# Graph layer: masked multi-head attention, feed-forward block, two layer norms

A Trainium2 kernel in raw Bass, and a series of changes to it. Each change is traced through the code, then its result is given.

The first of three stages projects 512-token blocks in pairs: the tensor engine transposes and multiplies, the scalar engine copies out the high parts of keys and queries, the vector engine writes the low parts and the values, and the sync engine stores the parts to DRAM. The second stage walks over units, one head of one 128-row tile each, with eight key chunks per unit (`CHUNKS` is 8, the count that the four-deep rings, the branch at `c == 6` and the SBUF size allow). In each step the tensor engine scores unit `u`, transposes the exponentials of unit `u - 2` and accumulates context for earlier units, while the vector engine masks, takes maxima and normalises and the scalar engine exponentiates and stores rows. The third stage applies the output projection, the layer norms and the feed-forward block. Within a stage only counting semaphores order the engines; loops use register indices, with the first steps unrolled so that waits on buffers not yet used are left out.

## The inputs

The reference program's inputs, by name, type and shape:

~~~text
x: float32 [4096, 256]
adj: int32 [4096, 4096]
L0_gnn_Wq: float32 [256, 256]
L0_gnn_bq: float32 [256]
L0_gnn_Wk: float32 [256, 256]
L0_gnn_bk: float32 [256]
L0_gnn_Wv: float32 [256, 256]
L0_gnn_bv: float32 [256]
L0_gnn_Wo: float32 [256, 256]
L0_gnn_bo: float32 [256]
L0_gnn_W1: float32 [1024, 256]
L0_gnn_b1: float32 [1024]
L0_gnn_W2: float32 [256, 1024]
L0_gnn_b2: float32 [256]
L0_gnn_ln1_g: float32 [256]
L0_gnn_ln1_b: float32 [256]
L0_gnn_ln2_g: float32 [256]
L0_gnn_ln2_b: float32 [256]
~~~

## The kernel

This version passes the check below. Parts that the changes do not touch are left out, as marked.

~~~python
import concourse.bass as bass
from concourse import mybir
from contextlib import ExitStack
def build_gnn_layer(nc, x, adj, Wq, bq, Wk, bk, Wv, bv, Wo, bo, W1, b1, W2, b2,
                    ln1_g, ln1_b, ln2_g, ln2_b, out):
    fp32, fp32r, bf16, i32 = (mybir.dt.float32, mybir.dt.float32r, mybir.dt.bfloat16, mybir.dt.int32)
    ALU, ACT, AX = mybir.AluOpType, mybir.ActivationFunctionType, mybir.AxisListType
    ds = bass.ds
    N, D = x.shape
    FF = W1.shape[0]
    P = 128
    BANK = 512
    HEADS, DK = 8, 32
    GROUP = P // DK
    GROUPS = HEADS // GROUP
    HALVES = 4
    KB = D // P
    FB = FF // P
    TILES = N // P
    SUB = BANK // P
    BLOCKS = N // BANK
    SCALE = float(DK) ** -0.5
    MASKED = -1.0e9 / SCALE
    LOWEST = -3.0e38
    EPS = 1e-5
    k_halves = nc.dram_tensor("k_halves", (HALVES, D, N), fp32, kind="Internal").ap()
    q_halves = nc.dram_tensor("q_halves", (HALVES, D, N), fp32, kind="Internal").ap()
    ctx_dram = nc.dram_tensor("ctx_rows", (N, D), fp32, kind="Internal").ap()
    def expected(eng):
        register = eng.alloc_register()
        eng.reg_mov(register, 0)
        return register
    def wait_then_add(eng, semaphore, register, step):
        eng.wait_ge(semaphore, register)
        eng.reg_alu(register, register, step, ALU.add)
    def allocators(stack):
        def sb(name, shape, dt=fp32):
            return stack.enter_context(nc.sbuf_tensor(name, shape, dt))
        def bank(name):
            return stack.enter_context(nc.psum_tensor(name, [P, BANK], fp32))
        def sem(name):
            return stack.enter_context(nc.semaphore(name))
        return sb, bank, sem
    def token_block(a, b):
        return a[ds(b * BANK, BANK), :].rearrange("(s p) d -> p s d", p=P)
    whole = ExitStack()
    with whole:
# ... lines 48 to 50 left out
        with ExitStack() as stage:
# ... lines 52 to 80 left out
            PAIRS = BLOCKS // 2
            STORES = 4 * HALVES
            def pairwise(eng, pair):
                pair(0)
                with eng.Fori(1, PAIRS) as i:
                    pair(i)
            def wait_reused(eng, semaphore, value):
                if not isinstance(value, int) or value > 0:
                    eng.wait_ge(semaphore, value)
            block = stage.enter_context(nc.Block())
            @block.gpsimd
            def _(pool):
                nc.gpsimd.memset(ident[:, :], 0.0).then_inc(ident_zeroed, 1)
                pool.wait_ge(ident_zeroed, 1)
                nc.gpsimd.affine_select(out=ident[:, :], in_=ident[:, :], compare_op=ALU.not_equal,
                                        fill=1.0, base=0, pattern=[[-1, P]],
                                        channel_multiplier=1).then_inc(ident_ready, 1)
            @block.sync
            def _(sp):
                for rows, w in zip(w_rows, (Wk, Wq, Wv)):
                    sp.dma_start(rows[:, :, :], w.rearrange("(f p) d -> p f d", p=P)).then_inc(w_in, 16)
                with nc.allow_non_contiguous_dma(reason="two columns of biases"):
                    sp.dma_start(bias_k[:, :], bk.rearrange("(f p) -> p f", p=P)).then_inc(bias_in, 16)
                    sp.dma_start(bias_q[:, :], bq.rearrange("(f p) -> p f", p=P)).then_inc(bias_in, 16)
                for s in range(2):
                    sp.dma_start(bias_v[:, s, :], bv.partition_broadcast(P)).then_inc(bias_in, 16)
                high_next, low_next = expected(sp), expected(sp)
                def pair(i):
                    first = isinstance(i, int)
                    for par in range(2):
                        wait_reused(sp, x_turned, 4 * i + 2 * par - 2 if not first else 0)
                        sp.dma_start(x_rows[par][:, :, :], token_block(x, 2 * i + par)).then_inc(x_in[par], 16)
                    for par in range(2):
                        cols = ds((2 * i + par) * BANK, BANK)
                        for o in range(4):
                            n = 8 * i + 4 * par + o
                            dst = (k_halves, q_halves)[o // KB]
                            rows = slice((o % KB) * P, (o % KB + 1) * P)
                            high_at = ((0, 2), (0, 1))[o // KB]
                            low_at = ((1, 3), (2, 3))[o // KB]
                            if first:
                                sp.wait_ge(high_ready, n + 1)
                            elif o == 0:
                                wait_then_add(sp, high_ready, high_next, 1)
                            else:
                                sp.wait_ge(high_ready, high_next)
                            for r in high_at:
                                sp.dma_start(dst[r, rows, cols],
                                             high[par][o][:, :].bitcast(fp32)).then_inc(halves_stored[par], 16)
                            if first:
                                sp.wait_ge(low_ready, n + 1)
                            else:
                                if o > 0:
                                    sp.reg_alu(high_next, high_next, 1, ALU.add)
                                sp.wait_ge(low_ready, low_next)
                            for r in low_at:
                                sp.dma_start(dst[r, rows, cols],
                                             low[par][o][:, :].bitcast(fp32)).then_inc(halves_stored[par], 16)
                            if not first:
                                sp.reg_alu(low_next, low_next, 1, ALU.add)
                pair(0)
                sp.reg_mov(high_next, 9)
                sp.reg_mov(low_next, 9)
                with sp.Fori(1, PAIRS) as i:
                    pair(i)
                for par in range(2):
                    sp.wait_ge(halves_stored[par], PAIRS * STORES * 16)
            @block.tensor
            def _(pe):
                pe.wait_ge(ident_ready, 1)
                pe.wait_ge(w_in, 48)
                for w in range(3):
                    if w == 2:
                        pe.wait_ge(w_copied, 1)
                    for c in range(KB):
                        for f in range(KB):
                            last = nc.tensor.transpose(w_ps[w % 2][:, c * D + f * P:c * D + (f + 1) * P],
                                                       w_rows[w][:, f, c * P:(c + 1) * P], ident[:, :])
                    last.then_inc(w_turned, 1)
                pe.wait_ge(w_copied, 3)
                def pair(i):
                    for par in range(2):
                        pe.wait_ge(x_in[par], 16 * i + 16)
                        wait_reused(pe, x_copied, 4 * i + 2 * par)
                        for c in range(KB):
                            for s in range(SUB):
                                last = nc.tensor.transpose(x_ps[c][:, s * P:(s + 1) * P],
                                                           x_rows[par][:, s, c * P:(c + 1) * P], ident[:, :])
                            last.then_inc(x_turned, 1)
                        pe.wait_ge(x_copied, 4 * i + 2 * par + 2)
                        for o in range(4):
                            w, f = o // KB, o % KB
                            n = 8 * i + 4 * par + o
                            wait_reused(pe, low_ready, n - 1)
                            for c in range(KB):
                                last = nc.tensor.matmul(qk_ps[o % 2][:, :], w_cols[w][:, c, f * P:(f + 1) * P],
                                                        x_cols[par][:, c, :], start=(c == 0), stop=(c == KB - 1))
                            last.then_inc(qk_done, 1)
                        for k in range(2):
                            wait_reused(pe, v_ready, 4 * i + 2 * par)
                            for s in range(2):
                                for c in range(KB):
                                    last = nc.tensor.matmul(
                                        v_ps[k][:, s * D:(s + 1) * D],
                                        x_cols[par][:, c, (2 * k + s) * P:(2 * k + s + 1) * P],
                                        w_cols[2][:, c, :], start=(c == 0), stop=(c == KB - 1))
                            last.then_inc(v_done, 1)
                pairwise(pe, pair)
            @block.scalar
            def _(act):
                for w in range(3):
                    act.wait_ge(w_turned, w + 1)
                    nc.scalar.activation(w_cols[w][:, :, :].rearrange("p c n -> p (c n)"), w_ps[w % 2][:, :],
                                         ACT.Copy).then_inc(w_copied, 1)
                act.wait_ge(bias_in, 64)
                def pair(i):
                    for par in range(2):
                        wait_reused(act, v_done, 4 * i + 2 * par - 2)
                        for c in range(KB):
                            act.wait_ge(x_turned, 4 * i + 2 * par + c + 1)
                            nc.scalar.activation(x_cols[par][:, c, :], x_ps[c][:, :], ACT.Copy).then_inc(x_copied, 1)
                        wait_reused(act, halves_stored[par], 16 * STORES * i)
                        for o in range(4):
                            bias = (bias_k, bias_q)[o // KB]
                            act.wait_ge(qk_done, 8 * i + 4 * par + o + 1)
                            nc.scalar.activation(high[par][o][:, :], qk_ps[o % 2][:, :], ACT.Identity,
                                                 bias=bias[:, o % KB:o % KB + 1]).then_inc(high_ready, 1)
                pairwise(act, pair)
            @block.vector
            def _(dve):
                dve.wait_ge(bias_in, 64)
                def pair(i):
                    for par in range(2):
                        wait_reused(dve, halves_stored[par], 16 * STORES * i)
                        for o in range(4):
                            bias = (bias_k, bias_q)[o // KB]
                            dve.wait_ge(high_ready, 8 * i + 4 * par + o + 1)
                            nc.vector.scalar_tensor_tensor(
                                out=low[par][o][:, :], in0=qk_ps[o % 2][:, :], scalar=bias[:, o % KB:o % KB + 1],
                                in1=high[par][o][:, :].bitcast(fp32), op0=ALU.add,
                                op1=ALU.subtract).then_inc(low_ready, 1)
                        for k in range(2):
                            dve.wait_ge(v_done, 4 * i + 2 * par + k + 1)
                            nc.vector.tensor_tensor(
                                v_sb[:, ds((2 * i + par) * SUB + 2 * k, 2), :],
                                v_ps[k][:, :].rearrange("p (s n) -> p s n", s=2), bias_v[:, :, :],
                                ALU.add).then_inc(v_ready, 1)
                pairwise(dve, pair)
        with ExitStack() as stage:
            sb, bank, sem = allocators(stage)
            CHUNKS = N // BANK
            CONV = 1024
            CONVS = N // CONV
            SCORES, TURNS = 2, 4
            UNITS = TILES * HEADS
            STEPS = 8
            k_stack = [sb(f"k_stack{h}", [P, N], fp32r) for h in range(GROUP)]
            q_stack = [sb(f"q_stack{i}", [P, GROUP, P], fp32r) for i in range(2)]
            exps = [sb(f"exps{i}", [P, N]) for i in range(4)]
# ... lines 240 to 247 left out
            neg_max = sb("neg_max", [P, 4])
            half_sums = sb("half_sums", [P, 4, 2])
            row_sum = sb("row_sum", [P, 4])
            inv_sum = sb("inv_sum", [P, 4])
            fold = sb("fold", [P, DK])
            ctx_cols = sb("ctx_cols", [P, P])
            ctx_rows = [sb(f"ctx_rows{i}", [P, P]) for i in range(2)]
            score_ps = [bank(f"score_ps{i}") for i in range(SCORES)]
            turn_ps = [bank(f"turn_ps{i}") for i in range(TURNS)]
            ctx_ps = bank("ctx_ps")
            fold_ps = bank("fold_ps")
            k_in = [sem(f"k_in{h}") for h in range(GROUP)]
            q_in = [sem(f"q_in{i}") for i in range(2)]
            adj_in = [sem(f"adj_in{i}") for i in range(2)]
            diag_in = sem("diag_in")
            adj_used = sem("adj_used")
            diag_step = sem("diag_step")
            mask_ready = sem("mask_ready")
            scored = sem("scored")
            masked = sem("masked")
# ... lines 268 to 272 left out
            dve_copied = sem("dve_copied")
            weighed = sem("weighed")
            ctx_copied = sem("ctx_copied")
            folded = sem("folded")
            sum_found = sem("sum_found")
            inv_ready = sem("inv_ready")
            normed = sem("normed")
            ctx_stored = [sem(f"ctx_stored{i}") for i in range(2)]
            fold_made = sem("fold_made")
            DVE_GROUPS = (0, 4)
            ACT_GROUPS = tuple(c for c in range(CHUNKS) if c not in DVE_GROUPS)
            def wait_copied(eng, unit, c):
                if c in DVE_GROUPS:
                    eng.wait_ge(dve_copied, len(DVE_GROUPS) * unit + DVE_GROUPS.index(c) + 1)
                else:
                    eng.wait_ge(act_copied, len(ACT_GROUPS) * unit + ACT_GROUPS.index(c) + 1)
            def every_step(eng, step, ahead_of_loop=None):
                for u in range(2):
                    step(u, u, u)
                half = UNITS // GROUPS
                for g in range(GROUPS):
                    first = 2 if g == 0 else g * half + 2
                    for u in range(first, first + STEPS - 2 if g == 0 else first + 6):
                        step(u, u % STEPS, u)
                    start = g * half + STEPS
                    if ahead_of_loop:
                        ahead_of_loop(start)
                    with eng.Fori(0, (half - STEPS) // STEPS) as i:
                        for j in range(STEPS):
                            step(start + STEPS * i + j, j, None)
                    if g < GROUPS - 1:
                        for u in range((g + 1) * half, (g + 1) * half + 2):
                            step(u, u % STEPS, u)
                for u in range(UNITS, UNITS + 4):
                    step(u, u % STEPS, u)
            def has(u, lag):
                return not isinstance(u, int) or 0 <= u - lag < UNITS
            def group_of(n, lag):
                return 0 if n - lag < UNITS // GROUPS else 1
            block = stage.enter_context(nc.Block())
            @block.sync
            def _(sp):
                def load_k(g):
                    for h in range(GROUP):
                        if g:
                            sp.wait_ge(scored, CHUNKS * (g * UNITS // GROUPS - GROUP + h + 1))
                        rows = ds((g * GROUP + h) * DK, DK)
                        for r in range(HALVES):
                            sp.dma_start(k_stack[h][r * DK:(r + 1) * DK, :].bitcast(fp32), k_halves[r, rows, :]).then_inc(k_in[h], 16)
                adj_used_next = expected(sp)
                def load_tile(g, tg, par, first):
                    t = g * TILES + tg
                    if not first:
                        sp.wait_ge(scored, CHUNKS * GROUP * (t - 1))
                    for r in range(HALVES):
                        src = q_halves[r, g * P:(g + 1) * P, ds(tg * P, P)].rearrange("(h d) n -> d h n", d=DK)
                        sp.dma_start(q_stack[par][r * DK:(r + 1) * DK, :, :].bitcast(fp32), src).then_inc(q_in[par], 16)
                    if not (first and par == 0):
                        sp.wait_ge(mask_ready, t)
                    sp.dma_start(adj_diag[:, :], adj[ds(tg * P, P), ds(tg * P, P)]).then_inc(diag_in, 16)
                    for c in range(CONVS):
                        if not isinstance(t, int):
                            wait_then_add(sp, adj_used, adj_used_next, 1)
                        elif t > 0 or c >= 2:
                            sp.wait_ge(adj_used, CONVS * t + c - 1)
                        sp.dma_start(adj_part[c % 2][:, :],
                                     adj[ds(tg * P, P), c * CONV:(c + 1) * CONV]).then_inc(adj_in[c % 2], 16)
                for g in range(GROUPS):
                    if g == 0:
                        load_k(0)
                    for par in range(2):
                        load_tile(g, par, par, g == 0)
                    if g:
                        load_k(g)
                    sp.reg_mov(adj_used_next, CONVS * (g * TILES + 2) - 1)
                    with sp.Fori(1, TILES // 2) as i:
                        for par in range(2):
                            load_tile(g, 2 * i + par, par, False)
            @block.gpsimd
            def _(pool):
                added_next, ready_next, masked_next = expected(pool), expected(pool), expected(pool)
                adj_in_next = [expected(pool) for _ in range(2)]
                def convert_tile(g, tg, par, first):
                    t = g * TILES + tg
                    looped = not isinstance(t, int)
                    pool.wait_ge(diag_in, 16 * t + 16)
                    pool.wait_ge(diag_step, 3 * t + 1)
                    nc.gpsimd.tensor_tensor(adj_diag[:, :], adj_diag[:, :], ident_i[:, :],
                                            ALU.add).then_inc(diag_step, 1)
                    if looped:
                        wait_then_add(pool, mask_ready, ready_next, 1)
                        wait_then_add(pool, diag_step, added_next, 3)
                    else:
                        pool.wait_ge(diag_step, 3 * t + 2)
                        if t > 0:
                            pool.wait_ge(mask_ready, t)
                    nc.gpsimd.tensor_scalar(mask_diag[:, :], adj_diag[:, :], 0.0, MASKED, ALU.is_equal,
                                            ALU.mult).then_inc(diag_step, 1)
                    for c in range(CONVS):
                        if looped:
                            wait_then_add(pool, adj_in[c % 2], adj_in_next[c % 2], 16)
                            wait_then_add(pool, masked, masked_next,
                                          CHUNKS // CONVS if c < CONVS - 1
                                          else CHUNKS * GROUP - (CONVS - 1) * CHUNKS // CONVS)
                        else:
                            pool.wait_ge(adj_in[c % 2], 16 * (CONVS // 2) * t + 16 * (c // 2) + 16)
                            if t >= 2:
                                pool.wait_ge(masked, last_use(t) + (c + 1) * CHUNKS // CONVS)
                        nc.gpsimd.tensor_scalar(mask[par][:, c * CONV:(c + 1) * CONV], adj_part[c % 2][:, :],
                                                0.0, MASKED, ALU.is_equal, ALU.mult).then_inc(adj_used, 1)
                    pool.wait_ge(adj_used, CONVS * t + CONVS)
                    pool.wait_ge(diag_step, 3 * t + 3)
                    nc.gpsimd.tensor_copy(mask[par][:, ds(tg * P, P)], mask_diag[:, :]).then_inc(diag_step, 1)
                    pool.wait_ge(diag_step, 3 * t + 4)
                    pool.sem_inc(mask_ready, 1)
                def last_use(t):
                    return CHUNKS * (GROUP * (t - 1) - 1)
                for g in range(GROUPS):
                    for par in range(2):
                        convert_tile(g, par, par, g == 0)
                    t = g * TILES + 2
                    pool.reg_mov(ready_next, t)
                    pool.reg_mov(added_next, 3 * t + 2)
                    pool.reg_mov(masked_next, last_use(t) + CHUNKS // CONVS)
                    for k in range(2):
                        pool.reg_mov(adj_in_next[k], 16 * (CONVS // 2) * t + 16)
                    with pool.Fori(1, TILES // 2) as i:
                        for par in range(2):
                            convert_tile(g, 2 * i + par, par, False)
            @block.tensor
            def _(pe):
                def step(u, m, n):
                    h = m % GROUP
                    par = m // GROUP
                    for c in range(CHUNKS):
                        if has(u, 0):
                            if c == 0 and h == 0:
                                pe.wait_ge(q_in[par], 8 * (u - m) + 16 * HALVES)
                            if c == 0 and n is not None and n % (UNITS // GROUPS) < GROUP:
                                pe.wait_ge(k_in[h], 16 * HALVES * (group_of(n, 0) + 1))
                            if n is None or n > 0 or c >= SCORES:
                                pe.wait_ge(masked, CHUNKS * u + c - SCORES + 1)
                            nc.tensor.matmul(score_ps[c % SCORES][:, :], q_stack[par][:, h, :],
                                             k_stack[h][:, c * BANK:(c + 1) * BANK],
                                             start=True, stop=True).then_inc(scored, 1)
                        if has(u, 2):
                            v = u - 2
                            if c % (CHUNKS // 2) == 0:
                                pe.wait_ge(exped, 2 * v + c // (CHUNKS // 2) + 1)
                            if c >= TURNS:
                                wait_copied(pe, v, c - TURNS)
                            elif n is None or n > 2:
                                wait_copied(pe, v - 1, c + CHUNKS - TURNS)
                            for j in range(SUB):
                                kt = c * SUB + j
                                last = nc.tensor.transpose(turn_ps[c % TURNS][:, j * P:(j + 1) * P],
                                                           exps[(m - 2) % 4][:, kt * P:(kt + 1) * P], ident[:, :])
                            last.then_inc(turned, 1)
                        lag, gr = (2, c - 2) if c >= 2 else (3, c + CHUNKS - 2)
                        if has(u, lag):
                            v = u - lag
                            wait_copied(pe, v, gr)
                            if gr == 0:
                                if n is None or n > 2:
                                    pe.wait_ge(ctx_copied, v)
                            head = (m - lag) % GROUP
                            for j in range(SUB):
                                kt = gr * SUB + j
                                last = nc.tensor.matmul(
                                    ctx_ps[j * DK:(j + 1) * DK, 0:P],
                                    v_heads(n, lag, kt, head),
                                    turned_sb[gr % 4][:, j * P:(j + 1) * P],
                                    start=(gr == 0), stop=(gr == CHUNKS - 1), tile_position=(0, j * DK))
                            last.then_inc(weighed, 1)
                        if c == 4 and has(u, 3):
                            v = u - 3
                            pe.wait_ge(ctx_copied, v + 1)
                            if n is None or n > 3:
                                pe.wait_ge(normed, v)
                            nc.tensor.matmul(fold_ps[:, 0:DK], ctx_cols[:, :], fold[:, :],
                                             start=True, stop=True).then_inc(folded, 1)
                loop_group = [0]
                def v_heads(n, lag, kt, head):
                    g = group_of(n, lag) if n is not None else loop_group[0]
                    f = (g * GROUP + head) * DK
                    return v_sb[:, kt, f:f + DK]
                def counted(u, m, n):
                    if n is not None:
                        loop_group[0] = group_of(n, 0)
                    step(u, m, n)
                pe.wait_ge(fold_made, GROUP)
                every_step(pe, counted)
            @block.scalar
            def _(act):
                def step(u, m, n):
                    for half in range(2):
                        if has(u, 1):
                            v, b = u - 1, (m - 1) % 4
                            if half == 0:
                                act.wait_ge(max_ready, v + 1)
                            cols = slice(half * N // 2, (half + 1) * N // 2)
                            nc.scalar.activation(exps[b][:, cols], exps[b][:, cols], ACT.Exp,
                                                 bias=neg_max[:, b:b + 1], scale=SCALE,
                                                 accum_out=half_sums[:, b, half:half + 1]).then_inc(exped, 1)
                        if has(u, 2):
                            v = u - 2
                            for c in ACT_GROUPS:
                                if c // (CHUNKS // 2) != half:
                                    continue
                                act.wait_ge(turned, CHUNKS * v + c + 1)
                                if n is None or n > 2 or c >= 4:
                                    act.wait_ge(weighed, CHUNKS * v + c - 3)
                                nc.scalar.activation(turned_sb[c % 4][:, :], turn_ps[c % TURNS][:, :],
                                                     ACT.Copy).then_inc(act_copied, 1)
                    if m % GROUP == 3 and (n is None or n >= 7):
                        act.wait_ge(normed, u - 3)
                        par = ((m - 7) % STEPS) // GROUP
                        store(u - 7, n, par)
                def store(v, n, par):
                    g = group_of(n, 7) if n is not None else loop_group[0]
                    row = (v - g * (UNITS // GROUPS)) * (P // GROUP)
                    act.dma_start(ctx_dram[ds(row, P), g * P:(g + 1) * P],
                                  ctx_rows[par][:, :]).then_inc(ctx_stored[par], 16)
                loop_group = [0]
                def counted(u, m, n):
                    if n is not None:
                        loop_group[0] = group_of(n, 0)
                    step(u, m, n)
                every_step(act, counted)
                for par in range(2):
                    act.wait_ge(ctx_stored[par], 16 * TILES * GROUPS // 2)
            @block.vector
            def _(dve):
                nc.vector.tensor_copy(ident_i[:, :], ident[:, :]).then_inc(diag_step, 1)
                for j in range(GROUP):
                    nc.vector.tensor_copy(fold[j * DK:(j + 1) * DK, :],
                                          ident[j * DK:(j + 1) * DK, j * DK:(j + 1) * DK]).then_inc(fold_made, 1)
                scored_next = expected(dve)
                def step(u, m, n):
                    h, par = m % GROUP, m // GROUP
                    for c in range(CHUNKS):
                        if has(u, 0):
                            if c == 0:
                                if h == 0:
                                    dve.wait_ge(mask_ready, tile_count(u - m, par))
                                if n is None or n >= 4:
                                    dve.wait_ge(turned, CHUNKS * (u - 3))
                            if n is None:
                                wait_then_add(dve, scored, scored_next, 1)
                            else:
                                dve.wait_ge(scored, CHUNKS * u + c + 1)
                            cols = slice(c * BANK, (c + 1) * BANK)
                            nc.vector.tensor_tensor_reduce(
                                out=exps[m % 4][:, cols], in0=score_ps[c % SCORES][:, :], in1=mask[par][:, cols],
                                scale=1.0, scalar=LOWEST, op0=ALU.add, op1=ALU.max,
                                accum_out=part_max[:, m % 2, c:c + 1]).then_inc(masked, 1)
                        if c in DVE_GROUPS and has(u, 2):
                            v = u - 2
                            dve.wait_ge(turned, CHUNKS * v + c + 1)
                            if n is None or n > 2 or c >= 4:
                                dve.wait_ge(weighed, CHUNKS * v + c - 3)
                            nc.vector.tensor_copy(turned_sb[c % 4][:, :], turn_ps[c % TURNS][:, :]).then_inc(dve_copied, 1)
                        if c == 1 and has(u, 2):
                            v, b = u - 2, (m - 2) % 4
                            dve.wait_ge(exped, 2 * v + 2)
                            nc.vector.tensor_tensor(row_sum[:, b:b + 1], half_sums[:, b, 0:1],
                                                    half_sums[:, b, 1:2], ALU.add).then_inc(sum_found, 1)
                        if c == 3 and has(u, 2):
                            v, b = u - 2, (m - 2) % 4
                            dve.wait_ge(sum_found, v + 1)
                            nc.vector.reciprocal(inv_sum[:, b:b + 1], row_sum[:, b:b + 1]).then_inc(inv_ready, 1)
                        if c == 2 and has(u, 3):
                            v = u - 3
                            dve.wait_ge(weighed, CHUNKS * (v + 1))
                            if n is None or n > 3:
                                dve.wait_ge(folded, v)
                            nc.vector.tensor_copy(ctx_cols[:, :], ctx_ps[:, 0:P]).then_inc(ctx_copied, 1)
                        if c == 6 and has(u, 3):
                            v, b = u - 3, (m - 3) % 4
                            tile_par = ((m - 3) % STEPS) // GROUP
                            dve.wait_ge(folded, v + 1)
                            dve.wait_ge(inv_ready, v + 1)
                            if b == 0 and (n is None or n > 8):
                                dve.wait_ge(ctx_stored[tile_par], 2 * (v - (m - 3) % STEPS))
                            nc.vector.tensor_scalar(ctx_rows[tile_par][:, b * DK:(b + 1) * DK], fold_ps[:, 0:DK],
                                                    inv_sum[:, b:b + 1], None, ALU.mult).then_inc(normed, 1)
                    if has(u, 0):
                        dve.wait_ge(masked, CHUNKS * u + CHUNKS)
                        nc.vector.reduce_max(row_max[:, m % 2:m % 2 + 1], part_max[:, m % 2, :],
                                             AX.X).then_inc(max_found, 1)
                        dve.wait_ge(max_found, u + 1)
                        nc.vector.tensor_scalar(neg_max[:, m % 4:m % 4 + 1], row_max[:, m % 2:m % 2 + 1], -SCALE,
                                                None, ALU.mult).then_inc(max_ready, 1)
                def tile_count(first, par):
                    if isinstance(first, int):
# ... lines 568 to 575 left out
        with ExitStack() as stage:
# ... lines 577 to 624 left out
            PAIRS = BLOCKS // 2
            block = stage.enter_context(nc.Block())
            @block.sync
            def _(sp):
                sp.dma_start(wo_rows[:, :, :], Wo.rearrange("(f p) d -> p f d", p=P)).then_inc(wts_in, 16)
                sp.dma_start(w1_rows[:, :, :], W1.rearrange("(f p) d -> p f d", p=P)).then_inc(wts_in, 16)
                sp.dma_start(w2_rows[:, :, :], W2.rearrange("(f p) d -> p f d", p=P)).then_inc(wts_in, 16)
                for k, a in row_names.items():
                    sp.dma_start(rows_of[k][:, :], a.partition_broadcast(P)).then_inc(rows_in, 16)
                with nc.allow_non_contiguous_dma(reason="eight columns of biases"):
                    sp.dma_start(b1_cols[:, :], b1.rearrange("(f p) -> p f", p=P)).then_inc(rows_in, 16)
                def load(b, par, first):
                    if not first:
                        sp.wait_ge(wo_read, 2 * b - 2)
                    sp.dma_start(ctx_in_sb[par][:, :, :], token_block(ctx_dram, b)).then_inc(ctx_in[par], 16)
                    sp.dma_start(x_in_sb[par][:, :, :], token_block(x, b)).then_inc(xr_in[par], 16)
                def store(b, par):
                    sp.wait_ge(final_ready, b + 1)
                    sp.dma_start(token_block(out, b), final[par][:, :, :]).then_inc(out_stored[par], 16)
                for par in range(2):
                    load(par, par, True)
                with sp.Fori(0, PAIRS - 1) as i:
                    for par in range(2):
                        load(2 * i + 2 + par, par, False)
                        store(2 * i + par, par)
                for par in range(2):
                    store(BLOCKS - 2 + par, par)
                for par in range(2):
                    sp.wait_ge(out_stored[par], 16 * PAIRS)
            NORM = 2 + 16
            def ln1_before(b):
                return NORM * (2 * b - 1)
            def ln2_before(b, last_block):
                return NORM * (2 * b + (1 if last_block else 2))
            def blockwise(eng, step):
                for b in range(3):
                    step(b, b % 2, b == 0, False)
                with eng.Fori(0, (BLOCKS - 4) // 2) as i:
                    for j in range(2):
                        step(2 * i + 3 + j, (3 + j) % 2, False, False)
                step(BLOCKS - 1, 1, False, True)
            @block.tensor
            def _(pe):
                pe.wait_ge(wts_in, 48)
                n = 0
                for rows, cols, nf in ((wo_rows, wo_cols, KB), (w1_rows, w1_cols, FB)):
                    for f0 in range(0, nf, 2):
                        if n >= 2:
                            pe.wait_ge(wt_copied, n - 1)
                        for c in range(KB):
# ... lines 675 to 735 left out
                turn_h1(0, 0)
                def step(b, par, first, last):
                    if not last:
                        project(b + 1, 1 - par, False)
                    up(b, par, first)
                    down(b, first)
                    if not last:
                        turn_h1(b + 1, 1 - par)
                blockwise(pe, step)
            @block.scalar
            def _(act):
                n = 0
                for cols, nf in ((wo_cols, KB), (w1_cols, FB)):
                    for f0 in range(0, nf, 2):
                        act.wait_ge(wt_turned, n + 1)
                        nc.scalar.activation(cols[:, :, f0 * P:(f0 + 2) * P],
                                             turn_ps[n % 2][:, :].rearrange("p (c n) -> p c n", c=KB),
                                             ACT.Copy).then_inc(wt_copied, 1)
                        n += 1
                for m0 in range(0, FB, 2):
                    act.wait_ge(wt_turned, n + 1)
                    nc.scalar.activation(w2_cols[:, m0:m0 + 2, :],
                                         turn_ps[n % 2][:, :].rearrange("p (m n) -> p m n", m=2),
                                         ACT.Copy).then_inc(wt_copied, 1)
                    n += 1
                act.wait_ge(rows_in, 16 * (len(row_names) + 1))
                def ctx_copy(b, first):
                    for c in range(KB):
                        act.wait_ge(c_turned, 4 * b + c + 1)
                        if not first:
                            act.wait_ge(wo_done, 2 * b)
                        nc.scalar.activation(ctx_t[:, c, :], turn_ps[c][:, :], ACT.Copy).then_inc(c_copied, 1)
                def h1_copy(b, par, early):
                    for c in range(KB):
                        act.wait_ge(c_turned, 4 * b + c + 3)
                        if not early:
                            act.wait_ge(up_done, FB * (b - 1))
                        nc.scalar.activation(h1_t[par][:, c, :], turn_ps[c][:, :], ACT.Copy).then_inc(c_copied, 1)
                def root(w, before):
                    act.wait_ge(ln_step, before + 11)
                    nc.scalar.activation(std[w][:, :], var_eps[w][:, :], ACT.Sqrt).then_inc(std_ready, 1)
                ctx_copy(0, True)
                root(0, 0)
                h1_copy(0, 0, True)
                def step(b, par, first, last):
                    if not last:
                        ctx_copy(b + 1, False)
                    for m in range(FB):
                        if m == 2 and not first:
                            root(1, ln2_before(b - 1, False))
                        act.wait_ge(up_done, FB * b + m + 1)
                        if not first:
                            act.wait_ge(down_done, 2 * b)
                        nc.scalar.activation(hidden[:, m, :], up_ps[m % 2][:, :], ACT.Relu,
                                             bias=b1_cols[:, m:m + 1]).then_inc(up_read, 1)
                    if not last:
                        root(0, ln1_before(b + 1))
                        h1_copy(b + 1, 1 - par, first)
                blockwise(act, step)
                root(1, ln2_before(BLOCKS - 1, True))
            @block.vector
            def _(dve):
# ... lines 798 to 869 left out
                ln1(0, 0, True)
                def step(b, par, first, last):
                    if not first:
                        ln2(b - 1, 1 - par, isinstance(b, int) and b < 3, False)
                    if not last:
                        ln1(b + 1, 1 - par, False)
                blockwise(dve, step)
                ln2(BLOCKS - 1, 1, False, True)
_INS = ["x", "adj", "L0_gnn_Wq", "L0_gnn_bq", "L0_gnn_Wk", "L0_gnn_bk", "L0_gnn_Wv", "L0_gnn_bv", "L0_gnn_Wo",
        "L0_gnn_bo", "L0_gnn_W1", "L0_gnn_b1", "L0_gnn_W2", "L0_gnn_b2", "L0_gnn_ln1_g", "L0_gnn_ln1_b",
        "L0_gnn_ln2_g", "L0_gnn_ln2_b"]
def kernel(**inputs):
# ... lines 882 to 887 left out
    for name in _INS:
        a = _np.ascontiguousarray(inputs[name])
        arrays[f"in_{name}"] = a
        args.append(nc.dram_tensor(f"in_{name}", a.shape, _mybir.dt.from_np(a.dtype), kind="ExternalInput").ap())
    out = nc.dram_tensor("out_h2", inputs["x"].shape, _mybir.dt.float32, kind="ExternalOutput").ap()
# ... lines 893 to 896 left out
~~~

## The check

Each version is built for the chip and then run in the instruction-level simulator with its race detector on. The run must end, and the outputs must be finite and agree with the reference within bounds. A version can fail by a data race (a PSUM bank conflict among them), a semaphore race, a deadlock, NaN or inf, wrong values, a read of memory that it has not written, or a refusal by the build. The simulator fills memory that was never written with NaN and refuses most reads of bytes that still belong to an earlier tile.

## Change 1, to the kernel above

~~~diff
--- before.py
+++ after.py
@@ -279,6 +279,7 @@
             normed = sem("normed")
             ctx_stored = [sem(f"ctx_stored{i}") for i in range(2)]
             fold_made = sem("fold_made")
+            BEHIND = 3
             DVE_GROUPS = (0, 4)
             ACT_GROUPS = tuple(c for c in range(CHUNKS) if c not in DVE_GROUPS)
             def wait_copied(eng, unit, c):
@@ -303,7 +304,7 @@
                     if g < GROUPS - 1:
                         for u in range((g + 1) * half, (g + 1) * half + 2):
                             step(u, u % STEPS, u)
-                for u in range(UNITS, UNITS + 4):
+                for u in range(UNITS, UNITS + 5):
                     step(u, u % STEPS, u)
             def has(u, lag):
                 return not isinstance(u, int) or 0 <= u - lag < UNITS
@@ -428,23 +429,23 @@
                                 last = nc.tensor.transpose(turn_ps[c % TURNS][:, j * P:(j + 1) * P],
                                                            exps[(m - 2) % 4][:, kt * P:(kt + 1) * P], ident[:, :])
                             last.then_inc(turned, 1)
-                        lag, gr = (2, c - 2) if c >= 2 else (3, c + CHUNKS - 2)
+                        lag, gr = (2, c - BEHIND) if c >= BEHIND else (3, c + CHUNKS - BEHIND)
                         if has(u, lag):
                             v = u - lag
                             wait_copied(pe, v, gr)
                             if gr == 0:
-                                if n is None or n > 2:
-                                    pe.wait_ge(ctx_copied, v)
-                            head = (m - lag) % GROUP
+                                if n is None or n > 3:
+                                    pe.wait_ge(ctx_copied, v - 1)
+                            head, side = (m - lag) % GROUP, (m - lag) % 2
                             for j in range(SUB):
                                 kt = gr * SUB + j
                                 last = nc.tensor.matmul(
-                                    ctx_ps[j * DK:(j + 1) * DK, 0:P],
+                                    ctx_ps[j * DK:(j + 1) * DK, side * P:(side + 1) * P],
                                     v_heads(n, lag, kt, head),
                                     turned_sb[gr % 4][:, j * P:(j + 1) * P],
                                     start=(gr == 0), stop=(gr == CHUNKS - 1), tile_position=(0, j * DK))
                             last.then_inc(weighed, 1)
-                        if c == 4 and has(u, 3):
+                        if c == BEHIND + 2 and has(u, 3):
                             v = u - 3
                             pe.wait_ge(ctx_copied, v + 1)
                             if n is None or n > 3:
@@ -484,12 +485,11 @@
                                     act.wait_ge(weighed, CHUNKS * v + c - 3)
                                 nc.scalar.activation(turned_sb[c % 4][:, :], turn_ps[c % TURNS][:, :],
                                                      ACT.Copy).then_inc(act_copied, 1)
-                    if m % GROUP == 3 and (n is None or n >= 7):
-                        act.wait_ge(normed, u - 3)
-                        par = ((m - 7) % STEPS) // GROUP
-                        store(u - 7, n, par)
+                        if half == 0 and m % GROUP == 0 and (n is None or n >= 8):
+                            act.wait_ge(normed, u - 4)
+                            store(u - 8, n, (m % STEPS) // GROUP)
                 def store(v, n, par):
-                    g = group_of(n, 7) if n is not None else loop_group[0]
+                    g = group_of(n, 8) if n is not None else loop_group[0]
                     row = (v - g * (UNITS // GROUPS)) * (P // GROUP)
                     act.dma_start(ctx_dram[ds(row, P), g * P:(g + 1) * P],
                                   ctx_rows[par][:, :]).then_inc(ctx_stored[par], 16)
@@ -541,13 +541,13 @@
                             v, b = u - 2, (m - 2) % 4
                             dve.wait_ge(sum_found, v + 1)
                             nc.vector.reciprocal(inv_sum[:, b:b + 1], row_sum[:, b:b + 1]).then_inc(inv_ready, 1)
-                        if c == 2 and has(u, 3):
-                            v = u - 3
+                        if c == BEHIND and has(u, 3):
+                            v, side = u - 3, (m - 3) % 2
                             dve.wait_ge(weighed, CHUNKS * (v + 1))
                             if n is None or n > 3:
                                 dve.wait_ge(folded, v)
-                            nc.vector.tensor_copy(ctx_cols[:, :], ctx_ps[:, 0:P]).then_inc(ctx_copied, 1)
-                        if c == 6 and has(u, 3):
+                            nc.vector.tensor_copy(ctx_cols[:, :], ctx_ps[:, side * P:(side + 1) * P]).then_inc(ctx_copied, 1)
+                        if c == BEHIND + 4 and has(u, 3):
                             v, b = u - 3, (m - 3) % 4
                             tile_par = ((m - 3) % STEPS) // GROUP
                             dve.wait_ge(folded, v + 1)
~~~

The change starts context matmuls three chunks behind, alternates them between two column ranges of `ctx_ps`, moves the fold, its copy and the normalisation one chunk later, and stores rows at lag 8. Two things are to be checked: whether vector reads and tensor writes of the `ctx_ps` bank never overlap, and whether `normed` at `u - 4` covers all four heads in the stored `ctx_rows[par]`.

In step `u` the tensor program ends unit `u - 3` with groups 5 to 7 at `c` 0 to 2 and begins unit `u - 2` at `c` 3. Take `u = 3`. The vector program's copy at `c == BEHIND` reads columns 0:128 of `ctx_ps` after `weighed` >= 8 and `scored` >= 28, the score matmul at `c` 3. Behind that matmul, unit 1 writes columns 128:256: group 0 waits for `dve_copied` >= 3, given at the vector's `c` 0, and group 1 at `c` 4 for `act_copied` >= 7. At `n` 3 no wait on `ctx_copied` is issued before the fold's at `c` 5, and the score at `c` 4 needs `masked` >= 27 only, the vector's `c` 2.

So nothing orders the copy against these two groups of unit 1. Both use one bank and shared quadrants; the Trainium skill's PSUM page says such accesses, made at the same time, collide even at disjoint columns, and that colliding reads mostly get wrong data.

For the store, `normed` >= `u - 4` counts units 0 to `u - 5`, and the rows hold units `u - 8` to `u - 5`. All four heads are covered. The unordered bank accesses remain a data race.

Verdict: it fails with a data race.

Result: the version failed with a data race.

~~~text
PsumBankConflict: PSUM bank conflict (core 0): DVE READ(ctx_ps) and the earlier PE WRITE(ctx_ps) both use PSUM bank 6, partitions 0-31, and nothing orders them: the earlier instruction is PE instruction #322 and engine DVE is only synchronized with PE instructions through #308. Two engines may not access one 2048-byte PSUM bank within the same 32-partition quadrant at the same time, reads included and whether or not their bytes overlap (here partitions 0-31 on PE and 0-127 on DVE): the bank is one single-ported RAM per partition and the hardware does not arbitrate. On trn2 the NEFF runs to completion and NRT reports TRAINIUM_NC_ERROR_TYPE_PSUM_COLLISION (NRT_EXEC_COMPLETED_WITH_ERR, code 1004), a colliding read can return corrupted data and a colliding Activation or DVE write is mostly dropped; measured for every pairing of a PE write, an Activation read or write and a DVE read or write in one block, clean across quadrants and across banks. Order the two with a semaphore wait, or put them on different banks. (neuron-cc's scheduler fences such pairs, in a pass concourse does not run; Tile serializes the accesses to each PSUM bank.)
[cut]
~~~

## Change 2, to the kernel above

~~~diff
--- before.py
+++ after.py
@@ -254,8 +254,7 @@
             ctx_rows = [sb(f"ctx_rows{i}", [P, P]) for i in range(2)]
             score_ps = [bank(f"score_ps{i}") for i in range(SCORES)]
             turn_ps = [bank(f"turn_ps{i}") for i in range(TURNS)]
-            ctx_ps = bank("ctx_ps")
-            fold_ps = bank("fold_ps")
+            ctx_ps = [bank(f"ctx_ps{i}") for i in range(2)]
             k_in = [sem(f"k_in{h}") for h in range(GROUP)]
             q_in = [sem(f"q_in{i}") for i in range(2)]
             adj_in = [sem(f"adj_in{i}") for i in range(2)]
@@ -279,6 +278,7 @@
             normed = sem("normed")
             ctx_stored = [sem(f"ctx_stored{i}") for i in range(2)]
             fold_made = sem("fold_made")
+            BEHIND = 3
             DVE_GROUPS = (0, 4)
             ACT_GROUPS = tuple(c for c in range(CHUNKS) if c not in DVE_GROUPS)
             def wait_copied(eng, unit, c):
@@ -303,7 +303,7 @@
                     if g < GROUPS - 1:
                         for u in range((g + 1) * half, (g + 1) * half + 2):
                             step(u, u % STEPS, u)
-                for u in range(UNITS, UNITS + 4):
+                for u in range(UNITS, UNITS + 5):
                     step(u, u % STEPS, u)
             def has(u, lag):
                 return not isinstance(u, int) or 0 <= u - lag < UNITS
@@ -428,28 +428,26 @@
                                 last = nc.tensor.transpose(turn_ps[c % TURNS][:, j * P:(j + 1) * P],
                                                            exps[(m - 2) % 4][:, kt * P:(kt + 1) * P], ident[:, :])
                             last.then_inc(turned, 1)
-                        lag, gr = (2, c - 2) if c >= 2 else (3, c + CHUNKS - 2)
+                        lag, gr = (2, c - BEHIND) if c >= BEHIND else (3, c + CHUNKS - BEHIND)
                         if has(u, lag):
                             v = u - lag
                             wait_copied(pe, v, gr)
                             if gr == 0:
-                                if n is None or n > 2:
-                                    pe.wait_ge(ctx_copied, v)
-                            head = (m - lag) % GROUP
+                                if n is None or n > 3:
+                                    pe.wait_ge(ctx_copied, v - 1)
+                            head, side = (m - lag) % GROUP, (m - lag) % 2
                             for j in range(SUB):
                                 kt = gr * SUB + j
                                 last = nc.tensor.matmul(
-                                    ctx_ps[j * DK:(j + 1) * DK, 0:P],
+                                    ctx_ps[side][j * DK:(j + 1) * DK, 0:P],
                                     v_heads(n, lag, kt, head),
                                     turned_sb[gr % 4][:, j * P:(j + 1) * P],
                                     start=(gr == 0), stop=(gr == CHUNKS - 1), tile_position=(0, j * DK))
                             last.then_inc(weighed, 1)
-                        if c == 4 and has(u, 3):
+                        if c == BEHIND + 2 and has(u, 3):
                             v = u - 3
                             pe.wait_ge(ctx_copied, v + 1)
-                            if n is None or n > 3:
-                                pe.wait_ge(normed, v)
-                            nc.tensor.matmul(fold_ps[:, 0:DK], ctx_cols[:, :], fold[:, :],
+                            nc.tensor.matmul(ctx_ps[(m - 3) % 2][:, P:P + DK], ctx_cols[:, :], fold[:, :],
                                              start=True, stop=True).then_inc(folded, 1)
                 loop_group = [0]
                 def v_heads(n, lag, kt, head):
@@ -484,12 +482,11 @@
                                     act.wait_ge(weighed, CHUNKS * v + c - 3)
                                 nc.scalar.activation(turned_sb[c % 4][:, :], turn_ps[c % TURNS][:, :],
                                                      ACT.Copy).then_inc(act_copied, 1)
-                    if m % GROUP == 3 and (n is None or n >= 7):
-                        act.wait_ge(normed, u - 3)
-                        par = ((m - 7) % STEPS) // GROUP
-                        store(u - 7, n, par)
+                        if half == 0 and m % GROUP == 0 and (n is None or n >= 8):
+                            act.wait_ge(normed, u - 4)
+                            store(u - 8, n, (m % STEPS) // GROUP)
                 def store(v, n, par):
-                    g = group_of(n, 7) if n is not None else loop_group[0]
+                    g = group_of(n, 8) if n is not None else loop_group[0]
                     row = (v - g * (UNITS // GROUPS)) * (P // GROUP)
                     act.dma_start(ctx_dram[ds(row, P), g * P:(g + 1) * P],
                                   ctx_rows[par][:, :]).then_inc(ctx_stored[par], 16)
@@ -541,20 +538,20 @@
                             v, b = u - 2, (m - 2) % 4
                             dve.wait_ge(sum_found, v + 1)
                             nc.vector.reciprocal(inv_sum[:, b:b + 1], row_sum[:, b:b + 1]).then_inc(inv_ready, 1)
-                        if c == 2 and has(u, 3):
-                            v = u - 3
+                        if c == BEHIND and has(u, 3):
+                            v, side = u - 3, (m - 3) % 2
                             dve.wait_ge(weighed, CHUNKS * (v + 1))
                             if n is None or n > 3:
                                 dve.wait_ge(folded, v)
-                            nc.vector.tensor_copy(ctx_cols[:, :], ctx_ps[:, 0:P]).then_inc(ctx_copied, 1)
-                        if c == 6 and has(u, 3):
+                            nc.vector.tensor_copy(ctx_cols[:, :], ctx_ps[side][:, 0:P]).then_inc(ctx_copied, 1)
+                        if c == BEHIND + 4 and has(u, 3):
                             v, b = u - 3, (m - 3) % 4
                             tile_par = ((m - 3) % STEPS) // GROUP
                             dve.wait_ge(folded, v + 1)
                             dve.wait_ge(inv_ready, v + 1)
                             if b == 0 and (n is None or n > 8):
                                 dve.wait_ge(ctx_stored[tile_par], 2 * (v - (m - 3) % STEPS))
-                            nc.vector.tensor_scalar(ctx_rows[tile_par][:, b * DK:(b + 1) * DK], fold_ps[:, 0:DK],
+                            nc.vector.tensor_scalar(ctx_rows[tile_par][:, b * DK:(b + 1) * DK], ctx_ps[(m - 3) % 2][:, P:P + DK],
                                                     inv_sum[:, b:b + 1], None, ALU.mult).then_inc(normed, 1)
                     if has(u, 0):
                         dve.wait_ge(masked, CHUNKS * u + CHUNKS)
~~~

The change gives `ctx_ps` two alternating banks, puts the fold result in columns of the same bank instead of `fold_ps`, and moves context work and row stores later. Two things are to be checked: whether each fold result is read before context matmuls two units later write its `ctx_ps` bank, and whether the fold's `start=True` falls in a bank with no open accumulation.

Unit `v` is folded at `c` 5 of step `v + 3` into columns 128:160 of its bank, after `ctx_copied` >= `v + 1`, and the vector program reads that result at `c` 7 of the same step. The bank's next writer is group 0 of unit `v + 2`, at `c` 3 of step `v + 4`. Its `ctx_copied` wait speaks only of columns 0:128. Its `wait_copied(pe, v, gr)`, however, needs `dve_copied` at `2 * (v + 2) + 1`, and the vector program gives that count at `c` 0 of step `v + 4`, behind the fold's read. The Trainium skill's PSUM page calls the vector queue strict FIFO, so the read is over before the bank is written.

A `start=True` matmul on 128 partitions clears the written bits of its whole bank. At `c` 5 of step `u` the fold uses the bank of unit `u - 3`, whose group 7 ran at `c` 2. The accumulation then open is unit `u - 2`, of the other parity and so in the other bank. Unit `u - 1` later opens with its own `start`, so no partial sum is lost.

`normed` at `u - 4` covers units `u - 8` to `u - 5`, and step `UNITS + 4` stores the last tile.

Verdict: it passes the check.

Result: the version passed the check.

## Change 3, to the kernel above

~~~diff
--- before.py
+++ after.py
@@ -171,13 +171,13 @@
                         for o in range(4):
                             w, f = o // KB, o % KB
                             n = 8 * i + 4 * par + o
-                            wait_reused(pe, low_ready, n - 1)
+                            pe.wait_ge(low_ready, 8 * i if par == 0 and o < 2 else n - 1)
                             for c in range(KB):
                                 last = nc.tensor.matmul(qk_ps[o % 2][:, :], w_cols[w][:, c, f * P:(f + 1) * P],
                                                         x_cols[par][:, c, :], start=(c == 0), stop=(c == KB - 1))
                             last.then_inc(qk_done, 1)
                         for k in range(2):
-                            wait_reused(pe, v_ready, 4 * i + 2 * par)
+                            pe.wait_ge(v_ready, 4 * i + 2 * par)
                             for s in range(2):
                                 for c in range(KB):
                                     last = nc.tensor.matmul(
~~~

The change makes the tensor program's waits on `low_ready` and `v_ready` unconditional, with the `low_ready` value set to `8 * i` for the first two projections of a pair. Two things are to be checked: whether the vector program can reach `8 * i` without later tensor work, and whether every wait in the first pair has a value that builds and lets `qk_ps` and `v_ps` be written.

Projection `n` increments `low_ready` once, after the vector program's read of `qk_ps[o % 2]`. The count `8 * i` ends with projection `8 * i - 1`, the last of pair `i - 1`. The vector program needs `high_ready` >= `8 * i` for it, the scalar program needs `qk_done` >= `8 * i`, and that matmul stands ahead of the new wait in the tensor program. The value additions in between need `v_done` counts of the previous pair's first block, also issued earlier, and the `halves_stored` waits concern pairs before that one. So `8 * i` is reached without later tensor work. At `o` 0 it asks for one more than `n - 1`; at `o` 1 it equals `n - 1`.

In the first pair the `low_ready` values are 0, 0, 1, 2, then 3 to 6, and the `v_ready` values are 0 for the first block and 2 for the second. None is negative, and a wait for 0 is met at once. From `n` 2 on, `n - 1` covers projection `n - 2`, the previous user of that `qk_ps` bank. `4 * i + 2 * par` counts every addition of earlier blocks out of `v_ps`, two per block. Every write finds its bank read.

Verdict: it passes the check.

Result: the version passed the check.

## Change 4, on top of change 2

~~~diff
--- before.py
+++ after.py
@@ -434,7 +434,7 @@
                             wait_copied(pe, v, gr)
                             if gr == 0:
                                 if n is None or n > 3:
-                                    pe.wait_ge(ctx_copied, v - 1)
+                                    pe.wait_ge(normed, v - 1)
                             head, side = (m - lag) % GROUP, (m - lag) % 2
                             for j in range(SUB):
                                 kt = gr * SUB + j
~~~

The change makes the tensor program's wait before a unit's first context matmuls test `normed` instead of `ctx_copied`, at the same value `v - 1`. Two things are to be checked: whether `normed` can reach `v - 1` without any tensor instruction issued after the wait, and whether that count implies that `ctx_ps[side][:, 0:P]` of the bank's previous unit has been copied to `ctx_cols`.

The wait stands before group 0 of unit `v`, at `c` 3 of tensor step `v + 2`. `normed` grows by one per unit, so `v - 1` ends with unit `v - 2`, normalised at `c` 7 of vector step `v + 1`. That instruction needs `folded` >= `v - 1`, from the fold at `c` 5 of tensor step `v + 1`, and `inv_ready`, which rests on exponentials and sums of earlier steps. Just before the new wait, `wait_copied(pe, v, gr)` has already asked for `dve_copied` >= `2 * v + 1`, which the vector program gives at `c` 0 of step `v + 2`, behind that normalisation. So `normed` needs no tensor instruction issued after the wait. At `n` 2 and 3 the wait is not issued.

`side` alternates with the unit, so the bank's previous unit is `v - 2`. Its copy to `ctx_cols` increments `ctx_copied` to `v - 1`; its fold waits for that count and raises `folded` to `v - 1`; its normalisation waits for `folded` and only then raises `normed` to `v - 1`. The count therefore implies both the copy of columns 0:128 and the read of the fold's columns, and the bank is free for unit `v`.

Verdict: it passes the check.

Result: the version passed the check.
